# A change to a kernel

A Trainium2 kernel in raw Bass. Each change is traced through the code before it is run; then its result is given, and at the end why.

## The inputs

The reference program's inputs, by name, type and shape:

~~~text
x: float32 [16, 128, 1024]
ctx_4096: float32 [16, 128, 1024]
g_xattn: float32 [2]
g_ffn: float32 [2]
L0_xattn_Wq: float32 [1024, 1024]
L0_xattn_bq: float32 [1024]
L0_xattn_Wk: float32 [1024, 1024]
L0_xattn_bk: float32 [1024]
L0_xattn_Wv: float32 [1024, 1024]
L0_xattn_bv: float32 [1024]
L0_xattn_interference: float32 [16, 4, 4]
L0_xattn_amp: float32 [1]
L0_xattn_Wo: float32 [1024, 1024]
L0_xattn_bo: float32 [1024]
L0_ffn_W: float32 [1024, 1024]
L0_ffn_bias: float32 [1024]
L0_ffn_A: float32 [16, 16, 1024]
L0_ffn_Bf: float32 [16, 1024, 16]
L0_ffn_coeffs: float32 [16]
L0_ffn_scales: float32 [16]
L1_xattn_Wq: float32 [128, 128]
L1_xattn_bq: float32 [128]
L1_xattn_Wk: float32 [128, 128]
L1_xattn_bk: float32 [128]
L1_xattn_Wv: float32 [128, 128]
L1_xattn_bv: float32 [128]
L1_xattn_Wo: float32 [128, 128]
L1_xattn_bo: float32 [128]
L1_ffn_weight: float32 [1024, 1024]
L1_ffn_bias: float32 [1024]
L1_ffn_centroids: float32 [64, 1024]
L1_ffn_assignments: int32 [1024]
~~~

## The kernel

This version passes the check below. Parts that the changes do not touch are left out, as marked.

~~~python
from contextlib import ExitStack
import numpy as np
import concourse.bass as bass
from concourse import mybir
F32 = mybir.dt.float32
F32R = mybir.dt.float32r
BF16 = mybir.dt.bfloat16
I32 = mybir.dt.int32
ALU = mybir.AluOpType
ACT = mybir.ActivationFunctionType
X = mybir.AxisListType.X
P = 128
B = 16
D = 1024
NC = D // P
TOK = B * P
# ... lines 17 to 23 left out
NT1 = 9
NCL = 64
QS = 0.25
START = 16
def done(t):
    return t + START + 1
def free(t, depth=2):
    return t + START + 1 - depth
# ... lines 32 to 46 left out
def scope(nc, ctx):
# ... lines 48 to 51 left out
    def sem(name):
        ctx.sems.append(nc.alloc_semaphore(name=name))
        return ctx.sems[-1]
    return sb, ps, sem
def begin(eng, *sems):
    for s in sems:
        eng.sem_inc(s, START)
# ... lines 59 to 128 left out
class FoldedWeight:
# ... lines 130 to 150 left out
    def fold(self, pe, banks):
        if not self.base:
            begin(pe, self.folded)
# ... lines 154 to 166 left out
    def split_hi(self, act, banks):
        if not self.base:
            begin(act, self.hi_done)
# ... lines 170 to 176 left out
    def split_lo(self, dve, banks):
        if not self.base:
            begin(dve, self.lo_done)
# ... lines 180 to 188 left out
class PlainWeight:
# ... lines 190 to 218 left out
    def lowrank_product(self, pe, banks):
        begin(pe, self.lr)
# ... lines 221 to 229 left out
    def split_hi(self, act, banks=None):
        begin(act, self.hi_done)
# ... lines 232 to 240 left out
    def split_lo(self, dve, banks=None):
        begin(dve, self.lo_done)
# ... lines 243 to 296 left out
            a = dve.bn_stats(self.stats[:, k, h, :], src[:, h * 512:(h + 1) * 512])
        a.then_inc(self.step, 1)
        dve.wait_ge(self.step, 3 * t + 1)
        dve.memset(self.mark[:], 0.0)
        dve.bn_aggr(self.mv[:, k, :], self.stats[:, k, :, :]).then_inc(self.step, 1)
        dve.wait_ge(self.step, 3 * t + 2)
        dve.tensor_scalar(self.veps[:, k:k + 1], self.mv[:, k, 1:2], 1e-5, None, ALU.add).then_inc(self.step, 1)
        dve.wait_ge(self.root, t + 2)
        return dve.tensor_scalar(dst, src, self.mv[:, k, 0:1], self.rstd[:, k:k + 1], ALU.subtract, ALU.mult)
def project_q(nc, e):
    G = B // 2
    with Stage(nc) as ctx:
        sb, ps, sem = scope(nc, ctx)
        w = FoldedWeight(nc, ctx, e, "wq", e.i["Wq0"], QS)
        ln = Norm(nc, ctx, "qln")
        xin = sb("q_xin", [P, 2, D]); xn = sb("q_xn", [P, 2, D])
        xt = [sb("q_xt_hi", [P, 2, NC, 2 * P], F32R), sb("q_xt_lo", [P, 2, NC, 2 * P], F32R)]
        out = [sb("q_out_hi", [P, 2, 2 * P], F32R), sb("q_out_lo", [P, 2, 2 * P], F32R)]
        tb = ps("q_tb", [P, 4, 512]); qb = ps("q_qb", [P, 4, 512])
        x_in = [sem(f"q_x_in{k}") for k in range(2)]
        normed = sem("q_normed"); turned = sem("q_turned"); xhi = sem("q_xhi"); xlo = sem("q_xlo")
        mm = sem("q_mm"); qhi = sem("q_qhi"); qlo = sem("q_qlo")
        q_out = [sem(f"q_q_out{s}") for s in range(2)]
# ... lines 320 to 325 stand in the diff
                    sp.wait_ge(normed, free(2 * g + k))
                    sp.dma_start(xin[:, k, :], e.i["x"][2 * g + k]).then_inc(x_in[k], 16)
            def store(g, s):
                for o in range(NC):
                    sp.wait_ge(qlo, done(NC * g + o))
                    for part, dram in zip(out, e.q0):
                        sp.dma_start(dram[o * P:(o + 1) * P, bass.ts(g, 2 * P)],
# ... lines 333 to 339 stand in the diff
        @block.vector
        def _(dve):
            w.split_lo(dve, qb)
            begin(dve, normed, xlo, qlo)
            def inputs(g, s):
                for k in range(2):
                    dve.wait_ge(x_in[k], 16 * g + 16)
                    dve.wait_ge(turned, free(2 * g + k))
                    ln.run(dve, 2 * g + k, k, xin[:, k, :], xn[:, k, :]).then_inc(normed, 1)
                for k in range(2):
                    dve.wait_ge(xhi, done(2 * g + k))
                    for h in range(2):
                        at = (slice(None), s, slice(4 * h, 4 * h + 4), slice(k * P, (k + 1) * P))
                        a = dve.tensor_tensor(xt[1][at], tb[:, 2 * k + h, :].rearrange("p (c t) -> p c t", c=4),
                                              xt[0][at].bitcast(F32), ALU.subtract)
                    a.then_inc(xlo, 1)
            def outputs(g, s):
                for o in range(NC):
                    dve.wait_ge(qhi, done(NC * g + o))
                    dve.scalar_tensor_tensor(out[1][:, o % 2, :], qb[:, o % 4, 0:2 * P], e.bqf[:, o:o + 1],
                                             out[0][:, o % 2, :].bitcast(F32), ALU.add, ALU.subtract).then_inc(qlo, 1)
            one_ahead(dve, G, inputs, outputs)
        @block.scalar
        def _(act):
            w.split_hi(act, qb)
            begin(act, xhi, qhi)
            def inputs(g, s):
                for k in range(2):
                    act.wait_ge(turned, done(2 * g + k))
                    for h in range(2):
                        a = act.activation(xt[0][:, s, 4 * h:4 * h + 4, k * P:(k + 1) * P],
                                           tb[:, 2 * k + h, :].rearrange("p (c t) -> p c t", c=4), ACT.Copy)
                    a.then_inc(xhi, 1)
# ... lines 373 to 379 stand in the diff
        @block.tensor
        def _(pe):
            w.fold(pe, qb)
            begin(pe, turned, mm)
            w.ready(pe)
            def turn(g, s):
                for k in range(2):
                    pe.wait_ge(normed, done(2 * g + k))
                    pe.wait_ge(xlo, free(2 * g + k))
                    for c in range(NC):
                        m = pe.transpose(tb[:, 2 * k + c // 4, c % 4 * P:(c % 4 + 1) * P],
                                         xn[:, k, c * P:(c + 1) * P], e.ident[:])
                    m.then_inc(turned, 1)
            def product(g, s):
                pe.wait_ge(xlo, done(2 * g + 1))
                for o in range(NC):
                    pe.wait_ge(qlo, free(NC * g + o, 4))
                    three_passes(pe, qb[:, o % 4, 0:2 * P],
                                 lambda x, c: (w.hi, w.lo)[x][:, c, o * P:(o + 1) * P],
                                 lambda y, c: xt[y][:, s, c, :], range(NC)).then_inc(mm, 1)
            one_ahead(pe, G, turn, product)
def project_kv(nc, e):
    G = B // 2
    with Stage(nc) as ctx:
        sb, ps, sem = scope(nc, ctx)
        wk = FoldedWeight(nc, ctx, e, "wk", e.i["Wk0"])
        wv = FoldedWeight(nc, ctx, e, "wv", e.i["Wv0"], share=wk)
        cin = sb("kv_cin", [P, NC, 2 * P])
        ct = [sb("kv_ct_hi", [P, 2, NC, 2 * P], F32R), sb("kv_ct_lo", [P, 2, NC, 2 * P], F32R)]
        out = [sb("kv_k_hi", [P, 2, 2 * P], F32R), sb("kv_k_lo", [P, 2, 2 * P], F32R)]
        vout = sb("kv_v", [P, 2, D])
        kb = ps("kv_kb", [P, 4, 512]); vb = ps("kv_vb", [P, 4, 512])
        c_in = sem("kv_c_in"); chi = sem("kv_chi"); clo = sem("kv_clo"); mm = sem("kv_mm")
        khi = sem("kv_khi"); klo = sem("kv_klo"); vmm = sem("kv_vmm"); vdone = sem("kv_vdone")
        k_out = [sem(f"kv_k_out{s}") for s in range(2)]; v_out = [sem(f"kv_v_out{s}") for s in range(2)]
        block = ctx.enter_context(nc.Block())
# ... lines 416 to 421 stand in the diff
                sp.wait_ge(clo, free(g, 1))
                sp.dma_start(cin[:], ctx_t[:, :, bass.ts(g, 2 * P)]).then_inc(c_in, 16)
            def store(g, s):
                for o in range(NC):
                    sp.wait_ge(klo, done(NC * g + o))
                    for part, dram in zip(out, e.k0):
                        sp.dma_start(dram[o * P:(o + 1) * P, bass.ts(g, 2 * P)],
                                     part[:, o % 2, :].bitcast(F32)).then_inc(k_out[o % 2], 16)
                for k in range(2):
                    sp.wait_ge(vdone, 2 * (2 * g + k) + 2 + START)
# ... lines 432 to 439 stand in the diff
            wv.split_lo(dve, kb)
            begin(dve, clo, klo, vdone)
            def inputs(g, s):
                dve.wait_ge(chi, done(g))
                dve.tensor_tensor(ct[1][:, s], cin[:], ct[0][:, s].bitcast(F32), ALU.subtract).then_inc(clo, 1)
            def outputs(g, s):
                for o in range(NC):
                    dve.wait_ge(khi, done(NC * g + o))
# ... lines 448 to 454 stand in the diff
                                          e.bvf[:, h * 512:(h + 1) * 512], ALU.add).then_inc(vdone, 1)
            one_ahead(dve, G, inputs, outputs)
        @block.scalar
        def _(act):
            wk.split_hi(act, kb)
            wv.split_hi(act, kb)
            begin(act, chi, khi)
            def inputs(g, s):
                act.wait_ge(c_in, 16 * g + 16)
                act.wait_ge(vmm, 4 * g - 4 + START)
                act.activation(ct[0][:, s], cin[:], ACT.Copy).then_inc(chi, 1)
# ... lines 466 to 472 stand in the diff
        @block.tensor
        def _(pe):
            wk.fold(pe, kb)
            wv.fold(pe, kb)
            begin(pe, mm, vmm)
            wv.ready(pe)
            def product(g, s):
                pe.wait_ge(clo, done(g))
                for o in range(NC):
                    pe.wait_ge(klo, free(NC * g + o, 4))
                    three_passes(pe, kb[:, o % 4, 0:2 * P],
                                 lambda x, c: (wk.hi, wk.lo)[x][:, c, o * P:(o + 1) * P],
                                 lambda y, c: ct[y][:, s, c, :], range(NC)).then_inc(mm, 1)
                for k in range(2):
                    for h in range(2):
                        pe.wait_ge(vdone, free(4 * g + 2 * k + h, 4))
                        three_passes(pe, vb[:, 2 * k + h, :],
                                     lambda x, c: ct[x][:, s, c, k * P:(k + 1) * P],
                                     lambda y, c: (wv.hi, wv.lo)[y][:, c, h * 512:(h + 1) * 512],
                                     range(NC)).then_inc(vmm, 1)
            with pe.Fori(0, G // 2) as i:
                for s in range(2):
                    product(2 * i + s, s)
# ... lines 496 to 513 left out
class Units:
    def __init__(self, layer):
        self.layer = layer
        self.per_batch = NU if layer == 0 else NT1
        self.per_loop = 2 * self.per_batch
    def rows(self, s):
        return P if self.layer == 0 else t_range(s % NT1)[1]
    def first(self, s):
        return s % self.per_batch == 0
    def edge(self, s):
        return {0: 0, NT1 - 1: 1}.get(s % NT1) if self.layer == 1 else None
def attend(nc, e, layer):
    un = Units(layer)
    n = f"a{layer}_"
    with Stage(nc) as ctx:
        sb, ps, sem = scope(nc, ctx)
        if layer == 0:
# ... lines 531 to 535 left out
        heads = 64 if layer == 0 else UH * NT1
# ... lines 537 to 545 left out
        if layer == 1:
            bandf = sb(n + "bandf", [P, 3, P])
            band = sb(n + "band", [P, 3, 2, P], BF16)
            identb = sb(n + "identb", [P, P], BF16)
            edges = sb(n + "edges", [P, 2, 2])
            raw = sb(n + "raw", [P, UH])
            low = sb(n + "low", [P, 2, UH])
            epad = sb(n + "epad", [P, 2, UH])
            den = sb(n + "den", [P, UH])
        s_bank = ps(n + "s_bank", [P, 4, 512]); t_bank = ps(n + "t_bank", [P, 2, 512])
        o_bank = ps(n + "o_bank", [P, 1, 512]); b_bank = ps(n + "b_bank", [P, 1, 512])
        zeroed = sem(n + "zeroed"); const = sem(n + "const")
        qk_in = [sem(n + f"qk_in{k}") for k in range(2)]
        v_in = [sem(n + f"v_in{k}") for k in range(2)]
        v_ready = sem(n + "v_ready")
        scored = sem(n + "scored"); maxed = sem(n + "maxed"); expd = sem(n + "expd")
        turned = sem(n + "turned"); ev_dve = sem(n + "ev_dve"); ev_act = sem(n + "ev_act")
        valued = sem(n + "valued"); ev_o = sem(n + "ev_o"); back = sem(n + "back")
        inv = sem(n + "inv"); padmax = sem(n + "padmax"); normed = sem(n + "normed")
        out_sem = [sem(n + f"out{k}") for k in range(2)]
        block = ctx.enter_context(nc.Block())
        upb = un.per_batch
        def scores(s):
# ... lines 569 to 574 stand in the diff
            sp.wait_ge(zeroed, 2)
            def halves(b, s):
                for h in range(2):
                    sp.wait_ge(scored, done(8 * b + 4 * h - 5))
                    for j in range(4):
                        q = e.q0[j // 2].rearrange("(h p r) t -> h r p t", h=2, r=32)
                        sp.dma_start(qs[32 * j:32 * j + 32, h, :, :].bitcast(F32),
                                     q[h, :, :, bass.ts(b, P)]).then_inc(qk_in[h], 16)
                        k = e.k0[j % 2].rearrange("(h p r) t -> h r p t", h=2, r=32)
                        for a in range(2):
                            r = 32 * j + 16 * a
                            sp.dma_start(ks[r:r + 16, h, :, a, :].bitcast(F32),
                                         k[h, 16 * a:16 * a + 16, :, bass.ts(b, P)]).then_inc(qk_in[h], 16)
            def batch(b, s):
                sp.wait_ge(scored, upb * (b - 1) + START)
                for j in range(4):
                    q = e.q1[j // 2].rearrange("b (p r) t -> b r p t", r=32)
                    sp.dma_start(qs[32 * j:32 * j + 32, s, :, :].bitcast(F32), q[b]).then_inc(qk_in[s], 16)
                    k = e.k1[j % 2].rearrange("b (p r) t -> b r p t", r=32)
                    for a in range(2):
                        r = 32 * j + 16 * a
                        sp.dma_start(ks[r:r + 16, s, :, a, :].bitcast(F32),
                                     k[b][16 * a:16 * a + 16]).then_inc(qk_in[s], 16)
            def load(b, s):
                (halves if layer == 0 else batch)(b, s)
                sp.wait_ge(v_ready, free(b))
                if layer == 0:
                    src = e.v0[b].rearrange("t (h d) -> t h d", d=HD)
                    sp.dma_start(vraw[:, s], src).then_inc(v_in[s], 16)
                else:
                    for i in range(NT1):
                        w0 = t_range(i)[2]
                        src = e.v1[b][w0:w0 + P, :].rearrange("t (h d) -> t h d", d=HD)
                        sp.dma_start(vraw[:, s, UH * i:UH * i + UH, :], src).then_inc(v_in[s], 16)
            def store(b, s):
                if layer == 0:
                    sp.wait_ge(normed, done(upb * b + upb - 1))
                    sp.dma_start(e.att0[b], att[:, s, :]).then_inc(out_sem[s], 16)
                else:
                    for i in range(NT1):
                        t0, m, _ = t_range(i)
                        sp.wait_ge(normed, done(upb * b + i))
                        o = (s * NT1 + i) % 2
# ... lines 618 to 624 stand in the diff
            pool.memset(mark[:], 0.0)
            pool.memset(vpad[:], 0.0).then_inc(zeroed, 1)
            pool.wait_ge(zeroed, 2)
            pool.memset(vpad[:, :, :, HD:HD + 1], 1.0).then_inc(zeroed, 1)
            pool.wait_ge(zeroed, 3)
            begin(pool, v_ready)
            with pool.Fori(0, B // 2) as i:
                for s in range(2):
                    b = 2 * i + s
                    pool.wait_ge(v_in[s], 16 * (i + 1) * (1 if layer == 0 else NT1))
                    pool.wait_ge(valued, upb * (b - 1) + START)
                    pool.wait_ge(v_ready, free(b, 1))
                    pool.tensor_tensor(mark[:], mark[:], mark[:], ALU.mult)
                    pool.tensor_copy(vpad[:, s, :, 0:HD], vraw[:, s]).then_inc(v_ready, 1)
        @block.vector
        def _(dve):
            begin(dve, maxed, ev_dve, ev_o, normed)
            if layer == 1:
                dve.wait_ge(const, 32)
                dve.tensor_copy(band[:], bandf[:].unsqueeze(2).to_broadcast([P, 3, 2, P]))
                dve.tensor_copy(identb[:], e.ident[:]).then_inc(const, 1)
            def maximum(u, s, i):
                m, k = un.rows(s), s % 2
# ... lines 648 to 652 left out
                nth = 4 * i + 2 * (s // NT1) + un.edge(s)
# ... lines 654 to 662 left out
                dve.tensor_copy(pt[:, k, 0:512].rearrange("p (h t) -> p h t", h=4)[:, :, 0:m],
                                t_bank[:, 0, :].rearrange("p (h t) -> p h t", h=4)[:, :, 0:m]).then_inc(ev_dve, 1)
            def value_out(u, s, i):
                m, k = un.rows(s), s % 2
                dve.wait_ge(valued, done(u))
                dve.wait_ge(back, free(u))
                dve.tensor_copy(osb[:, k, :].rearrange("p (g t) -> p g t", g=2)[:, :, 0:m],
                                o_bank[:, 0, 0:2 * P].rearrange("p (g t) -> p g t", g=2)[:, :, 0:m]).then_inc(ev_o, 1)
            def divide(u, s, i):
                m, k = un.rows(s), s % 2
                dve.wait_ge(back, done(u))
                o = b_bank[0:m, 0, 0:2 * P].rearrange("p (h d) -> p h d", d=HP)
                if un.edge(s) is None:
                    steps = u + 1 if layer == 0 else u + 4 * i + 2 * (s // NT1) + 2
                    dve.reciprocal(rinv[0:m, k, :], o[:, :, HD]).then_inc(inv, 1)
                else:
                    ed = un.edge(s)
                    steps = u + 4 * i + 2 * (s // NT1) + 2 + ed
                    dve.scalar_tensor_tensor(den[0:m, :], epad[0:m, ed, :], edges[0:m, ed, 0:1], o[:, :, HD],
                                             ALU.mult, ALU.add).then_inc(inv, 1)
                    dve.wait_ge(inv, steps - 1)
                    dve.reciprocal(rinv[0:m, k, :], den[0:m, :]).then_inc(inv, 1)
                dve.wait_ge(inv, steps)
# ... lines 686 to 699 stand in the diff
            staggered(dve, B * upb, un.per_loop, [(4, maximum), (2, turn_out), (1, value_out), (0, divide)])
        @block.scalar
        def _(act):
            begin(act, expd, ev_act)
            def exponential(u, s, i):
                m, k = un.rows(s), s % 2
                act.wait_ge(maxed, done(u))
                act.wait_ge(turned, free(u))
                if un.edge(s) is not None:
                    act.activation(epad[0:m, un.edge(s), :], low[0:m, un.edge(s), :], ACT.Exp)
                for h in range(UH):
                    a = act.activation(probs[0:m, k, h, :], scores(s)[0:m, h, :], ACT.Exp,
                                       bias=nmax[0:m, k, h:h + 1])
                a.then_inc(expd, 1)
            def turn_out(u, s, i):
                m, k = un.rows(s), s % 2
                act.wait_ge(turned, done(u))
                act.wait_ge(valued, free(u))
                act.activation(pt[:, k, 512:1024].rearrange("p (h t) -> p h t", h=4)[:, :, 0:m],
                               t_bank[:, 1, :].rearrange("p (h t) -> p h t", h=4)[:, :, 0:m],
                               ACT.Copy).then_inc(ev_act, 1)
            staggered(act, B * upb, un.per_loop, [(3, exponential), (2, turn_out)])
        @block.tensor
        def _(pe):
            begin(pe, scored, turned, valued, back)
            if layer == 1:
                pe.wait_ge(const, 33)
            def score(u, s, i):
                m, k = un.rows(s), s % 2
                if layer == 0:
                    slot = s // 4 % 2
                    if s % 4 == 0:
                        pe.wait_ge(qk_in[slot], 192 * (2 * i + s // 8 + 1))
                else:
                    slot = s // NT1
                    if un.first(s):
                        pe.wait_ge(qk_in[slot], 192 * (i + 1))
                pe.wait_ge(expd, free(u))
                for j in range(4):
                    out = s_bank[0:m, 2 * k + j // 2, (j % 2) * 256:(j % 2) * 256 + 256]
                    out = out.rearrange("p (a x) -> p a x", a=2)
                    if layer == 0:
                        a = pe.matmul(out, qs[:, slot, 4 * (s % 4) + j, :], ks[:, slot, 4 * (s % 4) + j, :, :],
                                      start=True, stop=True, skip_group_check=True)
                    else:
                        t0, _, w0 = t_range(s % NT1)
                        kind = {None: 1, 0: 0, 1: 2}[un.edge(s)]
                        pe.matmul(out, qs[:, slot, j, t0:t0 + m], ks[:, slot, j, :, w0:w0 + P],
# ... lines 748 to 760 left out
            def value(u, s, i):
                m, k = un.rows(s), s % 2
                slot = s // upb
                if un.first(s):
                    pe.wait_ge(v_ready, done(2 * i + slot))
# ... lines 766 to 768 left out
                for g in range(2):
                    for j in range(4):
                        h = 4 * g + j
                        a = pe.matmul(o_bank[32 * j:32 * j + 32, 0, g * P:g * P + m],
                                      vpad[:, slot, UH * (s % upb) + h, :], pt[:, k, h * P:h * P + m],
# ... lines 774 to 782 left out
            staggered(pe, B * upb, un.per_loop, [(4, score), (2, turn), (1, value), (0, turn_back)])
def attend0(nc, e):
    attend(nc, e, 0)
def gemm(nc, e, name, weight, src, resid, gate, bias, dst, mask=None):
    n = name + "_"
    ln_on = src is None
    with Stage(nc) as ctx:
        sb, ps, sem = scope(nc, ctx)
        w = weight(ctx)
        if ln_on:
            ln = Norm(nc, ctx, n + "ln")
        xin = sb(n + "xin", [P, 2, D])
        rows = sb(n + "rows", [P, 2, D])
        xt = [sb(n + "xt_hi", [P, 2, NC, P], F32R), sb(n + "xt_lo", [P, 2, NC, P], F32R)]
        biasb = sb(n + "biasb", [P, D])
        out = sb(n + "out", [P, 2, D])
        tb = ps(n + "tb", [P, 4, 512]); gb = ps(n + "gb", [P, 4, 512])
        bias_in = sem(n + "bias_in"); masked = sem(n + "masked")
        x_in = [sem(n + f"x_in{k}") for k in range(2)]
        ready = sem(n + "ready") if ln_on else None
        turned = sem(n + "turned"); xhi = sem(n + "xhi"); xlo = sem(n + "xlo"); mm = sem(n + "mm")
        based = sem(n + "based"); summed = sem(n + "res_added")
        out_sem = [sem(n + f"out{k}") for k in range(2)]
        block = ctx.enter_context(nc.Block())
        loads = 1 if ln_on else 2
# ... lines 808 to 813 stand in the diff
                sp.wait_ge(summed, free(t))
                sp.dma_start(xin[:, s, :], resid[t]).then_inc(x_in[s], 16)
                if not ln_on:
                    sp.dma_start(rows[:, s, :], src[t]).then_inc(x_in[s], 16)
            def store(t, s):
                sp.wait_ge(summed, done(t))
# ... lines 820 to 826 stand in the diff
                ln.pool(pool, B // 2)
        @block.vector
        def _(dve):
            dve.wait_ge(bias_in, 16)
            if mask is not None:
                dve.tensor_tensor(biasb[:], biasb[:], mask, ALU.mult).then_inc(masked, 1)
            w.split_lo(dve, gb)
            begin(dve, xlo, summed)
            if ln_on:
                begin(dve, ready)
            if mask is not None:
                dve.wait_ge(masked, 1)
            def inputs(t, s):
                dve.wait_ge(x_in[s], 16 * loads * (t - s) // 2 + 16 * loads)
                if ln_on:
                    dve.wait_ge(turned, free(t))
                    ln.run(dve, t, s, xin[:, s, :], rows[:, s, :]).then_inc(ready, 1)
                    dve.wait_ge(ready, done(t))
                dve.scalar_tensor_tensor(xin[:, s, :], biasb[:], gate(t), xin[:, s, :],
                                         ALU.mult, ALU.add).then_inc(based, 1)
                dve.wait_ge(xhi, done(t))
                a = dve.tensor_tensor(xt[1][:, s].rearrange("p (a c) t -> p a (c t)", a=2),
                                      tb[:, 2 * s:2 * s + 2, :],
                                      xt[0][:, s].rearrange("p (a c) t -> p a (c t)", a=2).bitcast(F32),
                                      ALU.subtract)
                a.then_inc(xlo, 1)
# ... lines 853 to 859 stand in the diff
        @block.scalar
        def _(act):
            w.split_hi(act, gb)
            begin(act, xhi)
            def turned_hi(t, s):
                act.wait_ge(turned, done(t))
                act.wait_ge(mm, free(t))
                act.activation(xt[0][:, s].rearrange("p (a c) t -> p a (c t)", a=2),
                               tb[:, 2 * s:2 * s + 2, :], ACT.Copy).then_inc(xhi, 1)
            with act.Fori(0, B // 2) as i:
                for s in range(2):
                    turned_hi(2 * i + s, s)
        @block.tensor
        def _(pe):
            if w.lowrank:
                w.lowrank_product(pe, gb)
            begin(pe, turned, mm)
            def turn(t, s):
                if ln_on:
                    pe.wait_ge(ready, done(t))
                else:
                    pe.wait_ge(x_in[s], 16 * loads * (t - s) // 2 + 16 * loads)
                pe.wait_ge(xlo, free(t))
# ... lines 883 to 894 left out
            one_ahead(pe, B, turn, product)
# ... lines 896 to 900 left out
    gemm(nc, e, "f0", lambda ctx: PlainWeight(nc, ctx, "f0", e.i["WfT0"], low), None, e.x1,
         lambda t: e.gate[:, 2:3], e.i["bf0"], e.x2)
def ffn1(nc, e):
    gemm(nc, e, "f1", lambda ctx: PlainWeight(nc, ctx, "f1", e.i["WfT1"], mask=e.row_mask[:]), None, e.x3,
         lambda t: e.token_gate[:, bass.ds(t, 1)], e.i["bf1"], e.out, mask=e.row_mask[:])
def project1(nc, e):
    with Stage(nc) as ctx:
        sb, ps, sem = scope(nc, ctx)
        ln = Norm(nc, ctx, "p1ln")
        wt = sb("p1_wt", [P, 4, P]); b = sb("p1_b", [P, 4]); bvb = sb("p1_bvb", [P, P])
        xin = sb("p1_xin", [P, 2, D]); xn = sb("p1_xn", [P, 2, D]); cin = sb("p1_cin", [P, 2, D])
        qk = [[sb(f"p1_{x}_{p}", [P, 2, D], F32R) for p in ("hi", "lo")] for x in "qk"]
        vout = sb("p1_v", [P, 2, NC, P])
        banks = [ps("p1_qb", [P, 2, 512]), ps("p1_kb", [P, 2, 512])]
        vb = ps("p1_vb", [P, 2, 512])
        w_in = sem("p1_w_in"); scaled = sem("p1_scaled")
        x_in = [sem(f"p1_x_in{k}") for k in range(2)]; c_in = [sem(f"p1_c_in{k}") for k in range(2)]
        normed = sem("p1_normed")
        mm = [sem("p1_qmm"), sem("p1_kmm")]; hi = [sem("p1_qhi"), sem("p1_khi")]
        lo = [sem("p1_qlo"), sem("p1_klo")]
        vmm = sem("p1_vmm"); vdone = sem("p1_vdone")
        out_sem = [sem(f"p1_out{k}") for k in range(2)]
        block = ctx.enter_context(nc.Block())
# ... lines 924 to 929 stand in the diff
                sp.wait_ge(mm[0], free(t))
                sp.dma_start(xin[:, s, :], e.x2[t]).then_inc(x_in[s], 16)
                sp.wait_ge(vmm, free(t))
                sp.dma_start(cin[:, s, :], e.i["ctx"][t]).then_inc(c_in[s], 16)
            def store(t, s):
                for j, dram in enumerate((e.q1, e.k1)):
                    sp.wait_ge(lo[j], done(t))
                    for p in range(2):
                        sp.dma_start(dram[p][t], qk[j][p][:, s, :].bitcast(F32)).then_inc(out_sem[s], 16)
                sp.wait_ge(vdone, done(t))
# ... lines 940 to 946 stand in the diff
        @block.vector
        def _(dve):
            begin(dve, normed, lo[0], lo[1], vdone)
            dve.wait_ge(w_in, 48)
            dve.tensor_scalar(wt[:, 0, :], wt[:, 0, :], QS, None, ALU.mult)
            dve.tensor_scalar(b[:, 0:1], b[:, 0:1], QS, None, ALU.mult).then_inc(scaled, 1)
            dve.wait_ge(scaled, 1)
            def inputs(t, s):
                dve.wait_ge(x_in[s], 8 * (t - s) + 16)
                dve.wait_ge(mm[0], free(t))
                ln.run(dve, t, s, xin[:, s, :], xn[:, s, :]).then_inc(normed, 1)
            def outputs(t, s):
                for j in (1, 0):
                    dve.wait_ge(hi[j], done(t))
                    dve.scalar_tensor_tensor(halves(qk[j][1][:, s, :]), banks[j][:], b[:, j:j + 1],
                                             halves(qk[j][0][:, s, :]).bitcast(F32),
# ... lines 963 to 969 stand in the diff
        @block.scalar
        def _(act):
            begin(act, hi[0], hi[1])
            act.wait_ge(scaled, 1)
# ... lines 974 to 980 stand in the diff
                                       bias=b[:, j:j + 1]).then_inc(hi[j], 1)
        @block.tensor
        def _(pe):
            begin(pe, mm[0], mm[1], vmm)
            pe.wait_ge(scaled, 1)
            with pe.Fori(0, B // 2) as i:
                for s in range(2):
                    t = 2 * i + s
                    pe.wait_ge(c_in[s], 16 * i + 16)
                    pe.wait_ge(lo[1], free(t, 1))
                    for h in range(2):
                        m = pe.matmul(banks[1][:, h, :], wt[:, 1, :], cin[:, s, h * 512:(h + 1) * 512],
                                      start=True, stop=True)
                    m.then_inc(mm[1], 1)
                    pe.wait_ge(vdone, free(t, 1))
                    for c in range(NC):
                        m = pe.matmul(vb[:, c // 4, c % 4 * P:(c % 4 + 1) * P], cin[:, s, c * P:(c + 1) * P],
                                      wt[:, 2, :], start=True, stop=True, skip_group_check=True)
                    m.then_inc(vmm, 1)
                    pe.wait_ge(normed, done(t))
                    pe.wait_ge(lo[0], free(t, 1))
                    for h in range(2):
                        m = pe.matmul(banks[0][:, h, :], wt[:, 0, :], xn[:, s, h * 512:(h + 1) * 512],
# ... lines 1004 to 1007 left out
def select(nc, e):
    with Stage(nc) as ctx:
        sb, ps, sem = scope(nc, ctx)
        ln = Norm(nc, ctx, "seln")
        wt = sb("se_wt", [P, P]); b = sb("se_b", [P, 4]); gbo = sb("se_gbo", [P, 1])
        cent = sb("se_cent", [P, NC, NCL]); iota = sb("se_iota", [NCL, 1])
        assign = sb("se_assign", [NCL, D], I32); onehot = sb("se_onehot", [NCL, D])
        a_in = sb("se_a", [P, 2, NC, P]); x2 = sb("se_x2", [P, 2, D])
        att_t = sb("se_att_t", [P, 2, D]); delta = sb("se_delta", [P, 2, D])
        x3 = sb("se_x3", [P, 2, D]); xn = sb("se_xn", [P, 2, D]); xt = sb("se_xt", [P, 2, NC, P])
        low = sb("se_low", [P, 2, 2]); ex = sb("se_ex", [P, 2, NCL]); total = sb("se_total", [P, 1]); share = sb("se_share", [P, 1])
        hits = sb("se_hits", [P, NCL]); seen = sb("se_seen", [P, NCL]); any_ = sb("se_any", [P, 1])
        ones = sb("se_ones", [P, 1]); sel = sb("se_sel", [NCL, P])
        ab = ps("se_ab", [P, 2, 512]); ob = ps("se_ob", [P, 2, 512]); xb = ps("se_xb", [P, 2, 512])
        lb = ps("se_lb", [P, 1, 512]); cb = ps("se_cb", [P, 1, 512])
        w_in = sem("se_w_in"); prep = sem("se_prep")
        ld = [sem(f"se_ld{k}") for k in range(2)]
        a_turned = sem("se_a_turned"); a_out = sem("se_a_out"); o_mm = sem("se_o_mm"); o_out = sem("se_o_out")
        summed = sem("se_summed"); normed = sem("se_normed"); x_turned = sem("se_x_turned")
        x_out = sem("se_x_out"); logit = sem("se_logit"); lowed = sem("se_lowed"); expd = sem("se_expd")
        small = sem("se_small"); chosen = sem("se_chosen"); fin = sem("se_fin"); fin_pe = sem("se_fin_pe")
        out_sem = [sem(f"se_out{k}") for k in range(2)]
        block = ctx.enter_context(nc.Block())
        halves = lambda a: a.rearrange("p (a b) -> p a b", a=2)
        def batches(eng, stages):
            pairs = [(lead, lambda t, s, i, f=f: f(t, s % 2, 2 * i + s // 2)) for lead, f in stages]
            staggered(eng, B, 4, pairs)
        @block.sync
        def _(sp):
            for dst, src in ((wt[:], e.i["WT1"][:, 3, :]), (b[:], e.i["b1"]),
                             (cent[:], e.i["centT"].rearrange("(c p) n -> p c n", p=P)),
                             (iota[:], e.i["iota"]), (assign[:], e.i["assign"].partition_broadcast(NCL))):
                sp.dma_start(dst, src).then_inc(w_in, 16)
            def load(t, s):
                sp.wait_ge(a_turned, free(t))
                sp.dma_start(a_in[:, s], e.att1[t].rearrange("(c p) o -> p c o", p=P)).then_inc(ld[s], 16)
                sp.wait_ge(summed, free(t))
                sp.dma_start(x2[:, s, :], e.x2[t]).then_inc(ld[s], 16)
            def store(t, s):
                sp.wait_ge(summed, done(t))
# ... lines 1048 to 1054 stand in the diff
        @block.vector
        def _(dve):
            begin(dve, summed, normed, lowed, chosen)
            dve.memset(seen[:], 0.0)
            dve.memset(ones[:], 1.0)
            dve.wait_ge(w_in, 80)
            dve.tensor_copy(onehot[:], assign[:]).then_inc(prep, 1)
            dve.wait_ge(prep, 1)
            dve.tensor_scalar(onehot[:], onehot[:], iota[:, 0:1], None, ALU.is_equal)
            dve.tensor_tensor(gbo[:], b[:, 3:4], e.gate[:, 1:2], ALU.mult).then_inc(prep, 1)
            dve.wait_ge(prep, 2)
# ... lines 1066 to 1072 stand in the diff
                ln.run(dve, t, s, x3[:, s, :], xn[:, s, :]).then_inc(normed, 1)
            def lowest(t, s, i):
                dve.wait_ge(logit, done(t))
                dve.tensor_reduce(low[:, s, 0:1], lb[:, 0, 0:NCL], X, ALU.max, negate=True).then_inc(small, 1)
                dve.wait_ge(small, 5 * t + 1)
                dve.tensor_scalar(low[:, s, 1:2], low[:, s, 0:1], 10.0, None, ALU.mult).then_inc(lowed, 1)
            def choose(t, s, i):
                dve.wait_ge(expd, done(t))
                dve.tensor_reduce(total[:], ex[:, s, :], X, ALU.add).then_inc(small, 1)
                dve.wait_ge(small, 5 * t + 2)
                dve.reciprocal(share[:], total[:]).then_inc(small, 1)
                dve.wait_ge(small, 5 * t + 3)
                dve.tensor_scalar(hits[:], ex[:, s, :], share[:, 0:1], 0.01, ALU.mult, ALU.is_gt).then_inc(small, 1)
                dve.wait_ge(small, 5 * t + 4)
                dve.tensor_tensor(seen[:], seen[:], hits[:], ALU.max)
                dve.tensor_reduce(any_[:], hits[:], X, ALU.max).then_inc(small, 1)
                dve.wait_ge(small, 5 * t + 5)
                dve.tensor_scalar(e.token_gate[:, bass.ds(t, 1)], any_[:], e.gate[:, 3:4], None,
                                  ALU.mult).then_inc(chosen, 1)
            batches(dve, [(2, residual), (0, lowest), (0, choose)])
            dve.wait_ge(fin_pe, 1)
            dve.tensor_scalar(sel[:], cb[0:NCL, 0, 0:1].to_broadcast([NCL, P]), 1.0, None, ALU.min).then_inc(fin, 1)
            dve.wait_ge(fin_pe, 2)
# ... lines 1096 to 1098 left out
        def _(act):
            begin(act, a_out, o_out, x_out, expd)
# ... lines 1101 to 1120 left out
        def _(pe):
            begin(pe, a_turned, o_mm, x_turned, logit)
# ... lines 1123 to 1149 left out
            pe.wait_ge(chosen, done(B - 1))
# ... lines 1151 to 1155 left out
def program(nc, ins, out, stages=99):
# ... lines 1157 to 1161 left out
    e.v0 = dram("v0", [B, P, D])
    e.att0 = dram("att0", [B, P, D])
    e.x1 = dram("x1", [B, P, D]); e.x2 = dram("x2", [B, P, D]); e.x3 = dram("x3", [B, P, D])
    e.q1 = [dram(f"q1_{n}", [B, P, D]) for n in ("hi", "lo")]
    e.k1 = [dram(f"k1_{n}", [B, P, D]) for n in ("hi", "lo")]
    e.v1 = dram("v1", [B, D, P]); e.att1 = dram("att1", [B, D, P])
    with ExitStack() as ctx:
# ... lines 1169 to 1171 left out
        e.token_gate = sb("token_gate", [P, B]); e.row_mask = sb("row_mask", [P, D])
# ... lines 1173 to 1177 left out
def layout(x, ctx_4096, g_xattn, g_ffn, L0_xattn_Wq, L0_xattn_bq, L0_xattn_Wk, L0_xattn_bk, L0_xattn_Wv, L0_xattn_bv,
# ... lines 1179 to 1187 left out
    for n, tile in enumerate((0, 1, NT1 - 1)):
# ... lines 1189 to 1191 left out
    for n, tile in enumerate((0, NT1 - 1)):
# ... lines 1193 to 1220 left out
def kernel(**inputs):
# ... lines 1222 to 1227 left out
    out = nc.dram_tensor("out", (B, P, D), F32, kind="ExternalOutput").ap()
# ... lines 1229 to 1231 left out
~~~

## The check

Each version is built for the chip and then run in the instruction-level simulator with its race detector on. The run must end, and the outputs must be finite and agree with the reference within bounds. A version can fail by a data race, a semaphore race, a deadlock, NaN or inf, wrong values, a read of memory that it has not written, or a refusal by the build. The simulator fills memory that was never written with NaN and refuses most reads of bytes that still belong to an earlier tile.

## Change 1, to the kernel above

~~~diff
--- before.py
+++ after.py
@@ -320,6 +320,7 @@
         block = ctx.enter_context(nc.Block())
         @block.sync
         def _(sp):
+            begin(sp, *q_out)
             w.load(sp)
             def load(g, s):
                 for k in range(2):
@@ -333,7 +334,7 @@
                                      part[:, o % 2, :].bitcast(F32)).then_inc(q_out[o % 2], 16)
             one_ahead(sp, G, load, store)
             for k in range(2):
-                sp.wait_ge(q_out[k], 32 * (NC // 2) * G)
+                sp.wait_ge(q_out[k], 32 * (NC // 2) * G + START)
         @block.gpsimd
         def _(pool):
             ln.pool(pool, G)
@@ -373,7 +374,7 @@
             def outputs(g, s):
                 for o in range(NC):
                     act.wait_ge(mm, done(NC * g + o))
-                    act.wait_ge(q_out[o % 2], 32 * ((NC // 2) * g + o // 2))
+                    act.wait_ge(q_out[o % 2], 32 * ((NC // 2) * g + o // 2) + START)
                     act.activation(out[0][:, o % 2, :], qb[:, o % 4, 0:2 * P], ACT.Identity,
                                    bias=e.bqf[:, o:o + 1]).then_inc(qhi, 1)
             one_ahead(act, G, inputs, outputs)
@@ -416,6 +417,7 @@
         ctx_t = e.i["ctxT"].rearrange("(c p) t -> p c t", p=P)
         @block.sync
         def _(sp):
+            begin(sp, *k_out, *v_out)
             wk.load(sp)
             wv.load(sp)
             def load(g, s):
@@ -432,8 +434,8 @@
                     sp.dma_start(e.v0[2 * g + k], vout[:, k, :]).then_inc(v_out[k], 16)
             one_ahead(sp, G, load, store)
             for k in range(2):
-                sp.wait_ge(k_out[k], 32 * (NC // 2) * G)
-                sp.wait_ge(v_out[k], 16 * G)
+                sp.wait_ge(k_out[k], 32 * (NC // 2) * G + START)
+                sp.wait_ge(v_out[k], 16 * G + START)
         @block.vector
         def _(dve):
             wk.split_lo(dve, kb)
@@ -448,7 +450,7 @@
                     dve.scalar_tensor_tensor(out[1][:, o % 2, :], kb[:, o % 4, 0:2 * P], e.bkf[:, o:o + 1],
                                              out[0][:, o % 2, :].bitcast(F32), ALU.add, ALU.subtract).then_inc(klo, 1)
                 for k in range(2):
-                    dve.wait_ge(v_out[k], 16 * g)
+                    dve.wait_ge(v_out[k], 16 * g + START)
                     for h in range(2):
                         dve.wait_ge(vmm, done(4 * g + 2 * k + h))
                         dve.tensor_tensor(vout[:, k, h * 512:(h + 1) * 512], vb[:, 2 * k + h, :],
@@ -466,7 +468,7 @@
             def outputs(g, s):
                 for o in range(NC):
                     act.wait_ge(mm, done(NC * g + o))
-                    act.wait_ge(k_out[o % 2], 32 * ((NC // 2) * g + o // 2))
+                    act.wait_ge(k_out[o % 2], 32 * ((NC // 2) * g + o // 2) + START)
                     act.activation(out[0][:, o % 2, :], kb[:, o % 4, 0:2 * P], ACT.Identity,
                                    bias=e.bkf[:, o:o + 1]).then_inc(khi, 1)
             one_ahead(act, G, inputs, outputs)
@@ -569,6 +571,7 @@
             return s_bank[:, 2 * (s % 2):2 * (s % 2) + 2, :].rearrange("p b (h x) -> p (b h) x", h=4)
         @block.sync
         def _(sp):
+            begin(sp, *out_sem)
             if layer == 1:
                 sp.dma_start(bandf[:], e.i["band"]).then_inc(const, 16)
                 sp.dma_start(edges[:], e.i["edges"]).then_inc(const, 16)
@@ -618,7 +621,7 @@
                         sp.dma_start(e.att1[b][t0:t0 + m, :], att[0:m, o, 0:P]).then_inc(out_sem[o], 16)
             one_ahead(sp, B, load, store)
             for k in range(2):
-                sp.wait_ge(out_sem[k], 16 * (B // 2) * (1 if layer == 0 else NT1))
+                sp.wait_ge(out_sem[k], 16 * (B // 2) * (1 if layer == 0 else NT1) + START)
         @block.gpsimd
         def _(pool):
             pool.memset(ks[:].bitcast(F32), 0.0).then_inc(zeroed, 1)
@@ -686,14 +689,14 @@
                 if layer == 0:
                     slot, unit = s // NU, s % NU
                     if unit == 0:
-                        dve.wait_ge(out_sem[slot], 16 * i)
+                        dve.wait_ge(out_sem[slot], 16 * i + START)
                     dst = att[:, slot, unit * P:(unit + 1) * P].rearrange("p (h d m) -> p h m d", h=2, m=M)
                     g = lambda a: a.rearrange("p (h m) d -> p h m d", h=2)
                     dve.tensor_tensor(dst, g(o[:, :, 0:HD]),
                                       g(rinv[:, k, :].unsqueeze(2).to_broadcast([P, UH, HD])),
                                       ALU.mult).then_inc(normed, 1)
                 else:
-                    dve.wait_ge(out_sem[k], 16 * (NT1 * i + s // 2))
+                    dve.wait_ge(out_sem[k], 16 * (NT1 * i + s // 2) + START)
                     dve.tensor_tensor(att[0:m, k, 0:P].rearrange("p (h d) -> p h d", d=HD), o[:, :, 0:HD],
                                       rinv[0:m, k, :].unsqueeze(2).to_broadcast([m, UH, HD]),
                                       ALU.mult).then_inc(normed, 1)
@@ -808,6 +811,7 @@
         halves = lambda a: a.rearrange("p (a b) -> p a b", a=2)
         @block.sync
         def _(sp):
+            begin(sp, *out_sem)
             sp.dma_start(biasb[:], bias.partition_broadcast(P)).then_inc(bias_in, 16)
             w.load(sp)
             def load(t, s):
@@ -820,7 +824,7 @@
                 sp.dma_start(dst[t], out[:, s, :]).then_inc(out_sem[s], 16)
             one_ahead(sp, B, load, store)
             for k in range(2):
-                sp.wait_ge(out_sem[k], 16 * (B // 2))
+                sp.wait_ge(out_sem[k], 16 * (B // 2) + START)
         if ln_on:
             @block.gpsimd
             def _(pool):
@@ -853,7 +857,7 @@
             def outputs(t, s):
                 dve.wait_ge(mm, done(t))
                 dve.wait_ge(based, t + 1)
-                dve.wait_ge(out_sem[s], 8 * (t - s))
+                dve.wait_ge(out_sem[s], 8 * (t - s) + START)
                 dve.scalar_tensor_tensor(halves(out[:, s, :]), gb[:, 2 * s:2 * s + 2, :], gate(t),
                                          halves(xin[:, s, :]), ALU.mult, ALU.add).then_inc(summed, 1)
             one_ahead(dve, B, inputs, outputs)
@@ -924,6 +928,7 @@
         halves = lambda a: a.rearrange("p (a b) -> p a b", a=2)
         @block.sync
         def _(sp):
+            begin(sp, *out_sem)
             for dst, src in ((wt[:], e.i["WT1"]), (b[:], e.i["b1"]), (bvb[:], e.i["bv1"].partition_broadcast(P))):
                 sp.dma_start(dst, src).then_inc(w_in, 16)
             def load(t, s):
@@ -940,7 +945,7 @@
                 sp.dma_start(e.v1[t].rearrange("(c p) o -> p c o", p=P), vout[:, s]).then_inc(out_sem[s], 16)
             one_ahead(sp, B, load, store)
             for k in range(2):
-                sp.wait_ge(out_sem[k], 80 * (B // 2))
+                sp.wait_ge(out_sem[k], 80 * (B // 2) + START)
         @block.gpsimd
         def _(pool):
             ln.pool(pool, B // 2)
@@ -963,7 +968,7 @@
                                              ALU.add, ALU.subtract).then_inc(lo[j], 1)
                     if j == 1:
                         dve.wait_ge(vmm, done(t))
-                        dve.wait_ge(out_sem[s], 40 * (t - s))
+                        dve.wait_ge(out_sem[s], 40 * (t - s) + START)
                         dve.tensor_tensor(vout[:, s], vb[:].rearrange("p a (c o) -> p (a c) o", o=P),
                                           bvb[:].unsqueeze(1).to_broadcast([P, NC, P]), ALU.add).then_inc(vdone, 1)
             one_ahead(dve, B, inputs, outputs)
@@ -974,7 +979,7 @@
             with act.Fori(0, B // 2) as i:
                 for s in range(2):
                     t = 2 * i + s
-                    act.wait_ge(out_sem[s], 80 * i)
+                    act.wait_ge(out_sem[s], 80 * i + START)
                     for j in (1, 0):
                         act.wait_ge(mm[j], done(t))
                         act.activation(halves(qk[j][0][:, s, :]), banks[j][:], ACT.Identity,
@@ -1048,7 +1053,7 @@
                 sp.dma_start(e.x3[t], x3[:, s, :]).then_inc(out_sem[s], 16)
             one_ahead(sp, B, load, store)
             for k in range(2):
-                sp.wait_ge(out_sem[k], 16 * (B // 2))
+                sp.wait_ge(out_sem[k], 16 * (B // 2) + START)
         @block.gpsimd
         def _(pool):
             ln.pool(pool, B // 2)
@@ -1066,7 +1071,7 @@
             def residual(t, s, i):
                 dve.wait_ge(ld[s], 32 * i + 32)
                 dve.wait_ge(o_out, done(t))
-                dve.wait_ge(out_sem[s], 16 * i)
+                dve.wait_ge(out_sem[s], 16 * i + START)
                 dve.tensor_tensor(x3[:, s, :], delta[:, s, :], x2[:, s, :], ALU.add).then_inc(summed, 1)
                 dve.wait_ge(summed, done(t))
                 dve.wait_ge(x_turned, free(t))
~~~

### Trace

1. The hunks, in order.
   - 320: `begin(sp, *q_out)` is added in `project_q`.
   - 334: the final wait on `q_out[k]` gains START.
   - 374: ACT's wait on `q_out[o % 2]` gains START.
   - 417: `begin(sp, *k_out, *v_out)` is added in `project_kv`.
   - 434: the final waits on `k_out[k]` and `v_out[k]` gain START.
   - 450: DVE's wait on `v_out[k]` gains START.
   - 468: ACT's wait on `k_out[o % 2]` gains START.
   - 571: `begin(sp, *out_sem)` is added in `attend`.
   - 621: its final wait gains START.
   - 689: both DVE waits in `divide` gain START.
   - 811, 824, 857: `gemm` gets a begin, a final wait and a DVE wait in `outputs`.
   - 928, 945, 968, 979: `project1` gets a begin, a final wait, a DVE wait and an ACT wait.
   - 1053 (old 1048): the final wait in `select` gains START.
   - 1071 (old 1066): DVE's wait in `residual` gains START.
   - No buffer, bank, shape or data index changes.

2. `project_q`. SP executes `eng.sem_inc(s, START)`, so `q_out[0]` and `q_out[1]` become 16. For g=0, o=0, ACT waits for 32*(4*0+0)+16 = 16, which the begin meets. At o=2 it waits for 48. The store of o=0 issued two DMAs (`for part, dram in zip(out, e.q0)`), each adding 16, so 16+32 = 48. A middle trip, g=3, o=5: 32*(12+2)+16 = 464. Before it `q_out[1]` took 14 stores of two DMAs, 448, plus 16. The last, g=7, o=7: 32*(28+3)+16 = 1008, from 31 earlier stores. The final wait is 32*4*8+16 = 1040, all 32 stores per parity. The counts agree.

3. Can a DMA increment meet the new wait for 16 in place of the begin? The first DMA on `q_out[0]` follows `sp.wait_ge(qlo, done(NC * g + o))`. That value needs DVE's `qlo` increment, which needs `qhi`, and ACT raises `qhi` after the `q_out` wait. So no DMA increment exists when the first wait is met. Later waits demand every increment issued so far: the next store on that semaphore sits behind the wait itself. The Trainium skill's DMA page warns that an intermediate count does not tell which bytes landed when two DMAs share a semaphore. Here each wait asks for the full total of both parts, so the warning does not bite.

4. The same page, "DMA: Bandwidth & Descriptors", says to dedicate a DMA's semaphore and that it must be 0 at first DMA use. Does the value 16 at first use break the new code? The offset is itself 16, every wait stays a multiple of 16, and the waits count it. In the printed code `const` mixes two DMA increments of 16 with DVE's `.then_inc(const, 1)`, with a wait for 32 between, but there the semaphore was 0 at its first DMA. The pages do not say what follows from a nonzero start, so this remains a small open risk, not a finding.

5. `project_kv`. `k_out` follows the same arithmetic: first wait 16, last 1008, final 1040. `v_out[k]` takes one DMA of 16 per g. DVE's waits are 16 at g=0, 64 at g=3, 128 at g=7, against 16+16g supplied. The final wait is 16*8+16 = 144. DVE's first `vout` write is released by the begin, which precedes `wk.load(sp)` and depends on nothing. This stage closes.

6. `attend`. Layer 0 issues one DMA per batch on `out_sem[s]`. The waits `16 * i + START` give 16, 64 (i=3) and 128 (i=7), and the final wait is 144. Layer 1 stores with `o = (s * NT1 + i) % 2`, which is the parity of the unit number 0..17 in a loop trip; each parity gets 9 DMAs per trip. `16 * (NT1 * i + s // 2) + START` gives 16 at i=0, s=0; at s=5 it gives 48, after units 1 and 3 (16+32). At i=7, s=17 it is 16*(63+8)+16 = 1152, and 71 DMAs plus the start give 1152. The final is 16*8*9+16 = 1168 = 16+72*16. The begin stands ahead of the `if layer == 1` loads, so both layers run it.

7. `gemm`. The begin precedes the bias load. The waits `8 * (t - s) + START`: t=0 or 1 gives 16, t=8 gives 80 after four DMAs on slot 0, t=15 gives 8*14+16 = 128 after seven. The final is 128+16 = 144. Both uses with and without `ln_on` share the begin.

8. `project1`. Per t, slot s receives four q/k DMAs and one `v1` DMA, 80. DVE's `40 * (t - s) + START` and ACT's `80 * i + START` agree: 16 at i=0, 256 at i=3, 576 at i=7. The final is 640+16 = 656. This closes too.

9. `select`. Who raises `out_sem` to 16? The semaphores are `out_sem = [sem(f"se_out{k}") for k in range(2)]`. The sync body reads `def _(sp):` and goes directly to `for dst, src in ((wt[:], ...`, then `load` and `store`. No `begin(sp, *out_sem)` stands there, and no hunk adds one. The hunk headers confirm it: the offset is +5 at old 1048, equal to the five begins added in `project_q`, `project_kv`, `attend`, `gemm` and `project1`. The other begins are `begin(dve, summed, normed, lowed, chosen)`, `begin(act, a_out, o_out, x_out, expd)` and `begin(pe, a_turned, o_mm, x_turned, logit)`; none names `out_sem`.

10. Could an omitted line supply the missing 16? Those lines are unchanged. If one had already added 16, the old `dve.wait_ge(out_sem[s], 16 * i)` would have allowed x3 slot reuse one store early, and the old final wait would have been met before the last store ended. The passing counts rest on a start of 0, so the semaphores begin at 0.

11. First trip in `select`, t=0, s=0, i=0. DVE's `residual` waits for `ld[0]` 32, then `o_out` 17, then `out_sem[0]` 16*0+16 = 16. The value is 0. Its only increment is the completion of `sp.dma_start(e.x3[t], x3[:, s, :]).then_inc(out_sem[s], 16)`. SP issues that after `sp.wait_ge(summed, done(t))`, which asks for 17. `summed` holds 16 from DVE's begin, and the 17th comes from `dve.tensor_tensor(x3[:, s, :], ...).then_inc(summed, 1)`, behind the blocked wait. DVE waits on SP's store and SP waits on DVE's sum.

12. Does any other path break the cycle? The loads raise `ld`, not `out_sem`, and later loads need `summed` too. DVE runs its stream in order, so `lowest`, `choose` and the later `fin_pe` part never come. PE's `pe.wait_ge(chosen, done(B - 1))` is never met either. Nothing releases the wait, on any schedule.

13. Weighing. The five converted stages keep their counts, and the nonzero start of a DMA semaphore is at most a possible objection. The certain fault is in `select`: both waits were shifted by START while the semaphores were never started. It is met at its first `residual`, before any x3 store, so `ffn1` never gets to write the output. The forecast is a deadlock.

Verdict before the run: it deadlocks (chance of passing: 2 in 100).

### Result

The version deadlocked.

~~~text
DeadlockException: Deadlock detected!
simulate(): machine quiescent with 7 timeline(s) still parked — deadlock:
  Core 0: DVE waits for SP, SP waits for DVE.
  The program has branches, so an instruction said to be still to come may never run.
  Core 0: DVE is stuck at I-11143 (TensorTensor, kernel.py:1075): se_out0 (Sem121) is 0 and must be >= 16. SP I-11072 (DMACopy, kernel.py:1053) would add 16, but comes 1 instruction after I-13004, where SP is stuck; 1 more instruction would add to it.
  Core 0: SP is stuck at I-13004 (FusedRegOps, just before kernel.py:1053): se_summed (Sem110) is 16 and must be >= 17. DVE I-11143 (TensorTensor, kernel.py:1075) would add 1, but DVE is stuck at it; 7 more instructions would add to it.
  Core 0: PL is stuck at I-11115 (TensorTensor, kernel.py:293): seln_step (Sem100) is 0 and must be >= 3. DVE I-11147 (BNStats, kernel.py:297) would add 1, but comes 3 instructions after I-11143, where DVE is stuck; 23 more instructions would add to it.
  Core 0: ACT is stuck at I-11557 (EventSemaphore, just before kernel.py:1110): se_a_turned (Sem106) is 18 and must be >= 19. PE I-11708 (Matmult, kernel.py:1133) would add 1, but comes 8 instructions after I-11700, where PE is stuck; 5 more instructions would add to it.
  Core 0: PE is stuck at I-11700 (EventSemaphore, just before kernel.py:1133): se_ld0 (Sem104) is 32 and must be >= 64. SP I-11080 (DMACopy, kernel.py:1048) would add 16, but comes 3 instructions after I-13004, where SP is stuck; 1 more instruction would add to it.
~~~

## Trying a fix

Steps 9 and 11 found this fault: `se_out0` is 0 where DVE's residual needs 16, while SP needs `se_summed` 17 and it holds 16. The repair must supply START on both `out_sem` semaphores from SP before its first store, as in the five converted stages.

~~~diff
--- before.py
+++ after.py
@@ -1040,4 +1040,5 @@
         @block.sync
         def _(sp):
+            begin(sp, *out_sem)
             for dst, src in ((wt[:], e.i["WT1"][:, 3, :]), (b[:], e.i["b1"]),
                              (cent[:], e.i["centT"].rearrange("(c p) n -> p c n", p=P)),
~~~

The begin raises both semaphores to 16 with no wait ahead of it, so residual passes at t=0 and t=1. At i=7 the wait is 128, from seven stores plus START; the final wait is 144, from eight. SP's begin precedes every store, so no new increment race is expected. `ffn1`, which the deadlock hid, uses the `gemm` code already run by `ffn0`. A fault in left-out lines is the small remaining risk. Chance of passing: 95 in 100.

The patched version passed the check.

The patched version passes, which confirms that `select` lacked only its start increments; it was not run on a chip. The patch cures the fault, gives up no overlap and keeps every shifted wait. One `begin` serves both semaphores, and neither was tested alone. The try's "`gemm` code already run by `ffn0`" is too wide: `ffn1` passes `mask=e.row_mask[:]`, which the printed "f0" call lacks, and the order of stages rests on left-out lines.

## Why change 1 failed

The deciding rule comes from the code: a wait offset by START needs a START increment that does not depend on that wait. Before the change `16 * i` was 0 on the first trip, so `residual` passed without any store; on later trips the wait held the reuse of an `x3` slot until that slot's last store had ended.

On a chip the failing version would hang as well, since no engine can supply the 16 (not run).

The trace in hindsight. The forecast was right. Step 9 decided it, by finding no `begin` on `out_sem` in `select`, and step 11 closed the cycle; both hold. The counts in steps 2 and 5 to 8 recompute, and the patched version fits them. Step 10 inferred a start of 0 across left-out lines, and the message bears it out. Step 4's doubt, a DMA semaphore that is not 0 at first DMA use against the Trainium skill's DMA page ("DMA: Bandwidth & Descriptors"), also applies to the patched version, in all six stages. The simulator accepts it; for the chip that stays unsettled (not run).

To carry over. When a change offsets semaphore waits by a starting value, pair every shifted wait, stage by stage, with the increment that supplies the offset, and check that this increment does not itself depend on the wait.
